# A change to a kernel

A Trainium2 kernel in raw Bass. Each change is traced through the code before it is run; then its result is given, and at the end why.

## The inputs

The reference program's inputs, by name, type and shape:

~~~text
x: float32 [16, 64, 512]
ctx_4096: float32 [16, 64, 512]
pos_BxS2: int32 [16, 64]
mask_BxSxS2_ik0: int32 [16, 64, 64]
L0_xattn_Wq: float32 [64, 64]
L0_xattn_bq: float32 [64]
L0_xattn_Wk: float32 [64, 64]
L0_xattn_bk: float32 [64]
L0_xattn_Wv: float32 [64, 64]
L0_xattn_bv: float32 [64]
L0_xattn_Wo: float32 [64, 64]
L0_xattn_bo: float32 [64]
L0_ffn_gate_w: float32 [512, 8]
L0_ffn_expert_w: float32 [8, 512, 512]
L1_ffn_gate_w: float32 [512, 8]
L1_ffn_up_w: float32 [512, 1024]
L1_ffn_down_w: float32 [1024, 512]
L1_ffn_fc1_w: float32 [512, 256]
L1_ffn_fc2_w: float32 [256, 512]
L1_ffn_expert_w: float32 [256, 256]
L1_ffn_ln_gamma: float32 [512]
L1_ffn_ln_beta: float32 [512]
L2_xattn_Wq: float32 [512, 4096]
L2_xattn_Wk: float32 [512, 1024]
L2_xattn_Wv: float32 [512, 1024]
L2_xattn_Wo: float32 [4096, 512]
L2_ffn_weight: float32 [512, 512]
L2_ffn_bias: float32 [512]
L2_ffn_centroids: float32 [64, 512]
L2_ffn_assignments: int32 [512]
L3_xattn_Wq: float32 [512, 512]
L3_xattn_bq: float32 [512]
L3_xattn_Wk: float32 [512, 512]
L3_xattn_bk: float32 [512]
L3_xattn_Wv: float32 [512, 512]
L3_xattn_bv: float32 [512]
L3_xattn_interference: float32 [16, 4, 4]
L3_xattn_amp: float32 [1]
L3_xattn_Wo: float32 [512, 512]
L3_xattn_bo: float32 [512]
L3_ffn_c1_w: float32 [16, 512]
L3_ffn_c2_w: float32 [1792, 16]
L3_ffn_w1: float32 [1792, 512]
L3_ffn_w2t: float32 [1792, 512]
~~~

## The kernel

This version passes the check below. Parts that the changes do not touch are left out, as marked.

~~~python
from contextlib import ExitStack
import numpy as np
import concourse.bass as bass
from concourse import mybir
F32 = mybir.dt.float32
F32R = mybir.dt.float32r
I32 = mybir.dt.int32
U32 = mybir.dt.uint32
ALU = mybir.AluOpType
ACT = mybir.ActivationFunctionType
AX = mybir.AxisListType.X
P = 128
B, S, D = 16, 64, 512
NT = B * S // P
DC = D // P
N = B * S
HALF = N // 2
EPS = 1e-5
NEG = -1e9
H0, WIN = 8, 16
HD0 = S // H0
PADL = WIN // 2
KW = D + WIN - 1
# ... lines 24 to 30 left out
INTER, BLK, RANK = 1792, 32, 16
NI = INTER // P
def chunked(w):
    k, n = w.shape
    return np.ascontiguousarray(w.reshape(k // P, P, n).transpose(1, 0, 2).reshape(P, -1))
def constants():
    k = np.arange(P)
    parts = {
        "ident": np.eye(P),
# ... lines 40 to 53 left out
    for name, a in parts.items():
        at[name] = (cols, cols + a.shape[1])
        cols += a.shape[1]
# ... lines 57 to 63 left out
def lay_out(i):
# ... lines 65 to 71 left out
    def rows(v):
        return np.broadcast_to(v[None, :], (P, v.shape[0]))
    a = {"x": chunked(x), "c": chunked(c), "ct": chunked(c.T), "const": constants()[0]}
# ... lines 75 to 81 left out
    a["ln1"] = np.concatenate([rows(f["L1_ffn_ln_gamma"]), rows(f["L1_ffn_ln_beta"])], 1)
# ... lines 83 to 87 left out
    a["pos"] = rows(f["pos_BxS2"].reshape(-1))
# ... lines 89 to 91 left out
    a["ffn2"] = np.concatenate([chunked(f["L2_ffn_weight"].T), chunked(f["L2_ffn_centroids"].T),
                                rows(f["L2_ffn_bias"])], 1)
    a["assign"] = rows(f["L2_ffn_assignments"])
# ... lines 95 to 98 left out
    inter = np.broadcast_to(inter, (DC, 4, P // 16, M3, M3)).reshape(DC, P, M3).transpose(1, 0, 2).reshape(P, -1)
    a["small3"] = np.concatenate([f[f"L3_xattn_b{n}"].reshape(DC, P).T for n in "qkv"]
                                 + [inter, rows(f["L3_xattn_amp"]), rows(f["L3_xattn_bo"])], 1)
    c1, c2 = np.zeros((D, 3 * BLK), np.float32), np.zeros((3 * BLK, INTER), np.float32)
    for j in range(3):
        c1[:, j * BLK:j * BLK + RANK] = f["L3_ffn_c1_w"].T
        c2[j * BLK:j * BLK + RANK] = f["L3_ffn_c2_w"].T
    a["c1"], a["c2"] = chunked(c1), c2
    a["w1"] = chunked(f["L3_ffn_w1"].T)
    a["w2"] = chunked(f["L3_ffn_w2t"])
    return {n: np.ascontiguousarray(v) for n, v in a.items()}
X, XT, CT, C, CONST = 0, 4096, 8192, 12288, 16384
CONST_AT = constants()[1]
NCONST = (max(b for _, b in CONST_AT.values()) + 7) // 8 * 8
SMALL = CONST + NCONST
R = (SMALL + 1024 + 7) // 8 * 8
WORDS = 53200
# ... lines 116 to 122 stand in the diff
        self.sem, self.base, self.total = sem, base, total
    def __call__(self, n):
        assert n > 0
        return self.sem, self.base + n
class Machine:
    def __init__(self, nc, ctx, dram, out):
        self.nc, self.ctx, self.dram, self.out = nc, ctx, dram, out
        self.at = (nc.sbuf_base + 31) // 32 * 32
        self.A = self.buf("arena", 0, R)
        self.plain, self.split, self.words = None, None, 0
        self.bank = ctx.enter_context(nc.psum_tensor("banks", [P, 8, 512], F32))
        self.spare, self.fresh = [], 156
        self.vector_self, self.vector_own = self.sem("vector_self"), 0
        self.half_set, self.var_done, self.rstd_done, self.xn_done = (
            self.sem(n) for n in ("half_set", "var_done", "rstd_done", "xn_done"))
        self.turned, self.xt_done = self.sem("turned"), self.sem("xt_done")
    def sem(self, name, total=None):
        if self.fresh:
            self.fresh -= 1
            s = Sem(self.ctx.enter_context(self.nc.semaphore(name)), 0, total)
        else:
            old = self.spare.pop(0)
            s = Sem(old.sem, old.base + old.total, total)
        if total:
            self.spare.append(s)
        return s
# ... lines 149 to 155 left out
    def f(self, at, n, *shape):
        if at < R:
            t = self.A[:, at:at + n]
        elif at < R + self.words:
            t = self.plain[:, at - R:at - R + n]
        else:
            return self.r(at, n, *shape).bitcast(F32)
        return shaped(t, shape)
    def r(self, at, n, *shape):
        at -= R + self.words
        assert at >= 0
        return shaped(self.split[:, at:at + n], shape)
    def const(self, name):
        lo, hi = CONST_AT[name]
        return self.A[:, CONST + lo:CONST + hi]
    def load(self, sp, to, src, sem, part=P):
        sp.dma_start(self.f(to, src.shape[-1])[0:part, :], src).then_inc(sem.sem, 16)
    def own(self, v, ins):
        ins.then_inc(self.vector_self.sem, 1)
        self.vector_own += 1
        v.wait_ge(*self.vector_self(self.vector_own))
    def moments(self, v, norm, t):
        f = self.f
        self.own(v, v.bn_stats(f(STAT + 6 * t, 6), f(X + t * D, D)))
        ins = v.bn_aggr(f(MEAN + 2 * t, 2), f(STAT + 6 * t, 6))
        if t % 4 == 3:
            self.own(v, ins)
            var = f(MEAN + 2 * (t - 3), 8, 4, 2)[:, :, 1]
            v.tensor_scalar(f(RSTD + t - 3, 4), var, EPS, None, ALU.add).then_inc(self.var_done.sem, 1)
# ... lines 185 to 189 left out
    def rsqrt_half(self, g, norm, h):
        f = self.f
        g.wait_ge(*self.var_done(2 * norm + h + 1))
        g.tensor_tensor(f(RSTD + 4 * h, 4), f(RSTD + 4 * h, 4), f(HALVES, 4), ALU.pow).then_inc(self.rstd_done.sem, 1)
    def scale(self, v, norm, xn):
        f = self.f
        for t in range(NT):
            if t % 4 == 0:
                v.wait_ge(*self.rstd_done(2 * norm + t // 4 + 1))
            v.tensor_scalar(f(xn + t * D, D), f(X + t * D, D), f(MEAN + 2 * t, 1), f(RSTD + t, 1), ALU.subtract,
                            ALU.mult).then_inc(self.xn_done.sem, 1)
def mm(pe, dst, lhsT, rhs, k=0, n=1):
    return pe.matmul(dst, lhsT=lhsT, rhs=rhs, start=(k == 0), stop=(k == n - 1))
def mm3(pe, dst, lhsT, rhs, k, n):
    for x, (i, j) in enumerate(((0, 0), (0, 1), (1, 0))):
        s = pe.matmul(dst, lhsT=lhsT[i], rhs=rhs[j], start=(k == 0 and x == 0), stop=(k == n - 1 and x == 2))
    return s
def stay_busy(m, pe, b, n):
    for _ in range(n):
        mm(pe, m.bank[:, b, 0:256], m.const("ident"), m.A[:, CONST:CONST + 256])
def turn4(m, pe, b, src):
    for c in range(DC):
        s = pe.transpose(m.bank[:, b, c * P:(c + 1) * P], src[:, c * P:(c + 1) * P], m.const("ident"))
    return s
def spread(t, count, step, n):
    return bass.AP(t.tensor, t.offset, [list(t.ap[0]), [step, count], [1, n]])
def attn0(m):
    f, A, bank, dram = m.f, m.A, m.bank, m.dram
    m.use("window", 2 * NT * KW + (1 + WIN) * D, 2 * WIN * D)
    K0, V0 = R, R + NT * KW
# ... lines 220 to 244 stand in the diff
    for what, t in todo:
        if what == "k" and t < 5:
            place[what, t] = t
        elif what == "q" and t in Q_BANK:
            place[what, t] = Q_BANK[t]
        else:
            place[what, t], ring = 5 + ring % 3, ring + 1
    cuts = [slice(c * P, (c + 1) * P) for c in range(4)]
    scale0 = HD0 ** -0.5
    bias0 = f(W0 + 4 * P, 4)
    dots = f(DOTS, WIN * D, WIN, D)
    hi, lo = m.r(ATT, WIN * D, WIN, D), m.r(ATT + WIN * D, WIN * D, WIN, D)
    def over_w(at, cut):
        return f(at, D)[:, cut].unsqueeze(1).broadcast_to([P, WIN, P])
    def sync(sp):
        m.load(sp, W0, dram["w0"], w0_in)
        for h in range(2):
            m.load(sp, C + h * 2048, dram["c"][:, h * 2048:(h + 1) * 2048], c_in[h])
        for h in range(2):
            m.load(sp, X + h * 2048, dram["x"][:, h * 2048:(h + 1) * 2048], x_in[h])
        m.load(sp, CONST, dram["const"], const_in)
    def tensor(pe):
        pe.wait_ge(*w0_in(16))
        for n, (what, t) in enumerate(todo):
# ... lines 269 to 276 left out
            mm(pe, bank[:, b, :], f(W0 + "qkv".index(what) * P, P),
               f((XT if what == "q" else C) + t * D, D)).then_inc(proj_mm.sem, 1)
        pe.wait_ge(*const_in(16))
        pe.wait_ge(*proj_out(24))
        at = CONST + CONST_AT["selw"][0] + P - 16
        begun = set()
        for w in range(WIN):
            if w >= 3:
                pe.wait_ge(*max_done(w - 2))
            for t in TURN:
                if t in ON_G:
                    pe.wait_ge(*prod_g(w * 3 + ON_G.index(t) + 1))
                else:
                    pe.wait_ge(*prod_v(w * 3 + [t in ts for ts in ON_V].index(True) + 1))
                sel = A[:, at - 16 * (t % 2):at - 16 * (t % 2) + 32]
                second = (w, t // 2) in begun
                begun.add((w, t // 2))
                pe.matmul(bank[t // 2 * 32:t // 2 * 32 + 32, 5 + w % 3, :], lhsT=sel, rhs=f(PROD + t * D, D),
                          start=not second, stop=second).then_inc(dots_mm.sem, 1)
# ... lines 296 to 335 stand in the diff
                v.wait_ge(*m.rstd_done(t // 4 + 1))
            v.tensor_scalar(f(XT + t * D, D), f(X + t * D, D), f(MEAN + 2 * t, 1), f(RSTD + t, 1), ALU.subtract,
                            ALU.mult).then_inc(m.xn_done.sem, 1)
        def top(w):
            v.wait_ge(*dots_out(w + 1))
            if w:
                v.wait_ge(*max_done(w))
            else:
                v.wait_ge(*pads_set(5))
            v.tensor_tensor(f(TOP, D), bank[:, 5 + w % 3, :], f(TOP, D), ALU.max).then_inc(max_done.sem, 1)
        v.wait_ge(*x_in[0](16))
        for t in range(4):
            m.moments(v, 0, t)
        v.wait_ge(*x_in[1](16))
        m.moments(v, 0, 4)
        for t in range(4):
            scale(t)
        for t in range(5, NT):
            m.moments(v, 0, t)
        for t in range(4, NT):
            scale(t)
        v.wait_ge(*pads_set(4))
        for w in range(WIN):
            for i, ts in enumerate(ON_V):
                t, n = ts[0], len(ts)
                if w == 0:
                    v.wait_ge(*proj_out(todo.index(("q", ts[-1])) + 1))
                else:
                    v.wait_ge(*dots_mm(NT * (w - 1) + TURN.index(ts[-1]) + 1))
                step = ts[-1] - t
                v.tensor_tensor(spread(f(PROD + t * D, D), n, step * D, D), bank[:, Q_BANK[t]:Q_BANK[t] + n, :],
                                spread(f(K0 + t * KW + w, D), n, step * KW, D), ALU.mult).then_inc(prod_v.sem, 1)
                if i == 1 and w:
                    top(w - 1)
        top(WIN - 1)
# ... lines 371 to 417 stand in the diff
        for at in (K0, V0):
            kv = f(at, NT * KW, NT, KW)
            g.memset(kv[:, :, 0:PADL], 0.0).then_inc(pads_set.sem, 1)
            g.memset(kv[:, :, PADL + D:KW], 0.0).then_inc(pads_set.sem, 1)
        g.memset(f(TOP, D), -3e38).then_inc(pads_set.sem, 1)
        m.rsqrt(g, 0)
        g.wait_ge(*pads_set(4))
        for w in range(WIN):
            for t in ON_G:
                if w == 0:
                    g.wait_ge(*proj_out(todo.index(("q", t)) + 1))
                else:
# ... lines 430 to 455 stand in the diff
        act.wait_ge(*w0_in(16))
        for n, (what, t) in enumerate(todo):
            act.wait_ge(*proj_mm(n + 1))
            b = bank[:, place[what, t], :]
            if what == "q":
                to = b if t in Q_BANK else f(XT + t * D, D)
            else:
                to = f((K0 if what == "k" else V0) + t * KW + PADL, D)
            j = "qkv".index(what)
            act.activation(to, b, ACT.Identity, bias=bias0[:, j:j + 1]).then_inc(proj_out.sem, 1)
        for w in range(WIN):
            act.wait_ge(*dots_mm(NT * (w + 1)))
            act.activation(f(DOTS + w * D, D), bank[:, 5 + w % 3, :], ACT.Copy).then_inc(dots_out.sem, 1)
        act.activation(seltr[:, :], f(CONST + CONST_AT["selt"][0], NT * P), ACT.Copy).then_inc(selt_done.sem, 1)
        for c, cut in enumerate(cuts):
# ... lines 471 to 477 stand in the diff
def gate_rows(m, act, mm_sem, mm_at, out_sem, to):
    for h in range(2):
        act.wait_ge(*mm_sem(mm_at + h + 1))
        act.activation(m.f(to + h * HALF, HALF)[0:E0, :], m.bank[0:E0, 4 + h, :], ACT.Copy).then_inc(out_sem.sem, 1)
def gate_turn(m, pe, rows_done, turned, to):
    pe.wait_ge(*rows_done(2))
    for t in range(NT):
        s = pe.transpose(m.bank[:, 7, t * E0:(t + 1) * E0], m.f(to + t * P, P)[0:E0, :], m.const("ident")[0:E0, 0:E0])
    s.then_inc(turned.sem, 1)
def ffn0(m):
    f, r, A, bank, dram = m.f, m.r, m.A, m.bank, m.dram
    LOT = DC * D
    XN, WREP = R, R + 4096
    GATE = R + 4096 + 128
    LOG = GATE + 32
    TOP8, IDX, TMP = LOG + 64, LOG + 128, LOG + 192
# ... lines 494 to 501 left out
    ghi, glo, gate_mm, rows_done, gate_turned = (
        m.sem(f"ffn0_{n}", k) for n, k in (("ghi", 1), ("glo", 1), ("gate_mm", 2), ("rows", 2), ("gturned", 1)))
# ... lines 504 to 523 left out
    def tensor(pe):
# ... lines 525 to 538 left out
        for e in range(E0):
            pe.wait_ge(*elo(e + 1))
            for t in range(NT):
                if e:
                    pe.wait_ge(*x_done((e - 1) * NT + t + 1))
                elif t == 7:
# ... lines 545 to 548 left out
    def vector(v):
        v.wait_ge(*start)
        m.scale(v, 1, XN)
        for t in range(NT):
            v.wait_ge(*m.xt_done(t + 1))
            v.tensor_tensor(xs[1][:, :, t * P:(t + 1) * P], bank[:, t % 4, :].rearrange("p (c n) -> p c n", c=DC),
                            xs[0][:, :, t * P:(t + 1) * P].bitcast(F32), ALU.subtract).then_inc(xlo.sem, 1)
        v.wait_ge(*ghi(1))
        v.tensor_tensor(r(GS + 32, 32), f(GATE, 32), r(GS, 32).bitcast(F32), ALU.subtract).then_inc(glo.sem, 1)
# ... lines 558 to 566 left out
        v.tensor_tensor(f(TMP, NT), top[:, :, 1], top[:, :, 0], ALU.subtract).then_inc(gap_done.sem, 1)
        v.wait_ge(*frac_done(1))
        m.own(v, v.tensor_scalar(f(TMP + 8, NT), f(TMP, NT), 1.0, None, ALU.add))
        m.own(v, v.reciprocal(f(TMP + 8, NT), f(TMP + 8, NT)))
        m.own(v, v.tensor_tensor(f(TMP, NT), f(TMP, NT), f(TMP + 8, NT), ALU.mult))
# ... lines 572 to 574 left out
        for j, weight in ((0, TMP + 8), (1, TMP)):
            m.own(v, v.tensor_tensor(pick[j], m.const("iota8").unsqueeze(2).broadcast_to([P, E0, NT]),
                                     idx[:, :, j].unsqueeze(1).broadcast_to([P, E0, NT]), ALU.is_equal))
            m.own(v, v.tensor_tensor(pick[j], pick[j], f(weight, NT).unsqueeze(1).broadcast_to([P, E0, NT]), ALU.mult))
        v.tensor_tensor(f(WREP, 64, E0, NT), pick[0], pick[1], ALU.add).then_inc(wrep_done.sem, 1)
# ... lines 580 to 582 left out
        for e in range(E0):
            for t in range(NT):
                v.wait_ge(*expert_mm(e * NT + t + 1))
                x = f(X + t * D, D)
                v.scalar_tensor_tensor(x, bank[:, t, :], f(WREP + e * NT + t, 1), x, ALU.mult, ALU.add).then_inc(x_done.sem, 1)
                if e == E0 - 1:
                    v.wait_ge(*x_done(e * NT + t + 1))
                    m.moments(v, 2, t)
# ... lines 591 to 617 left out
    def pool(g):
        g.wait_ge(*start)
        for e in range(E0):
            g.wait_ge(*ehi(e + 1))
            g.tensor_tensor(r(EXS + e % 2 * 2 * LOT + LOT, LOT), f(STAGED + e % 3 * LOT, LOT),
                            r(EXS + e % 2 * 2 * LOT, LOT).bitcast(F32), ALU.subtract).then_inc(elo.sem, 1)
# ... lines 624 to 630 left out
GATEH, GATEL, LOG1, TOP1, RW1, NMAX1, KSUM1 = (W0 + x for x in (0, 32, 64, 128, 192, 200, 208))
def attn1(m):
    f, A, bank, dram = m.f, m.A, m.bank, m.dram
    KE, XN, KV, KET = R, R + 4096, R + 8192, R + 28672
# ... lines 635 to 637 left out
    ups = [m.buf(f"up1_{n}", at, DC * INT1, F32R) for n, at in (("hi", UPH), ("lo", UP))]
    downs = [m.buf(f"down1_{n}", at, NU1 * D, F32R) for n, at in (("hi", DOWNH), ("lo", DOWN))]
    mixs = [m.buf(f"latent1_{n}", at, DC * D, F32R) for n, at in (("hi", MH), ("lo", ML))]
    gates = [m.buf(f"gate1_{n}", at, DC * E0, F32R) for n, at in (("hi", GATEH), ("lo", GATEL))]
# ... lines 642 to 653 left out
    wide_mm, q_done, o_mm, x_done = (m.sem(f"attn1_{n}", NT) for n in ("wide_mm", "q", "o_mm", "x"))
# ... lines 655 to 660 left out
    def tensor(pe):
# ... lines 662 to 670 left out
        for t in range(NT):
# ... lines 672 to 675 left out
            for c in range(DC):
                s = mm(pe, bank[:, 2 + t % 2, 0:P], f(KET + c * N + t * P, P), f(CT + c * N + t * P, P), c, DC)
            s.then_inc(kv_mm.sem, 1)
        for t in range(NT):
            at = CONST + CONST_AT["selw"][0] + P - 16 - 16 * (t % 2)
            pe.wait_ge(*xe_done(t + 1))
            s = mm(pe, bank[t // 2 * 32:t // 2 * 32 + 32, 4, :], A[:, at:at + 32], f(XN + t * D, D), t % 2, 2)
        s.then_inc(sums_mm.sem, 1)
        pe.wait_ge(*lat_in(16))
        for j in range(NL):
            for k in range(NL):
                s = mm(pe, bank[:, 6 + j, :], f(EXT + k * LAT1 + j * P, P), f(FC2 + k * D, D), k, NL)
            s.then_inc(prod_mm.sem, 1)
        pe.wait_ge(*rsum_done(1))
        def widen(t):
# ... lines 691 to 693 left out
            mm(pe, bank[:, t % 2, :], A[:, at:at + P], f(KE, D)).then_inc(wide_mm.sem, 1)
        def mix(c, k):
            if k == 0 and c >= 2:
                pe.wait_ge(*mix_out(c - 1))
            s = mm(pe, bank[:, 5 - c % 2, :], f(FC1T + k * D + c * P, P), f(PROD1 + k * D, D), k, NL)
# ... lines 699 to 703 left out
        for t in range(NT):
# ... lines 705 to 709 left out
            mm(pe, bank[:, 6 + t % 2, :], f(KV + t * P, P), f(XN + t * D, D)).then_inc(o_mm.sem, 1)
            mix(t // NL, t % NL)
    def vector(v):
        v.wait_ge(*ke_done(NT))
        m.own(v, v.reciprocal(f(KSUM, NT), f(KSUM, NT)))
        v.wait_ge(*m.rstd_done(2 * 2 + 2))
        m.own(v, v.tensor_tensor(f(NBIAS, NT), f(MEAN, 2 * NT, NT, 2)[:, :, 0], f(RSTD, NT), ALU.mult))
        v.tensor_scalar(f(NBIAS, NT), f(NBIAS, NT), -1.0, None, ALU.mult).then_inc(nbias_done.sem, 1)
        for t in range(NT):
            v.wait_ge(*kv_mm(t + 1))
            v.scalar_tensor_tensor(f(KV + t * P, P), bank[:, 2 + t % 2, 0:P], f(KSUM + t, 1), m.const("block8"),
                                   ALU.mult, ALU.mult).then_inc(kv_done.sem, 1)
        v.wait_ge(*sums_mm(1))
        v.reciprocal(f(KE, D), bank[:, 4, :]).then_inc(rsum_done.sem, 1)
        def query(t):
            v.wait_ge(*wide_mm(t + 1))
            xq = f(XN + t * D, D)
            v.tensor_tensor(xq, xq, bank[:, t % 2, :], ALU.mult).then_inc(q_done.sem, 1)
        query(0)
        for t in range(NT):
# ... lines 730 to 732 left out
            x = f(X + t * D, D)
            v.tensor_tensor(x, bank[:, 6 + t % 2, :], x, ALU.add).then_inc(x_done.sem, 1)
            v.wait_ge(*x_done(t + 1))
            m.moments(v, 3, t)
    def scalar(act):
# ... lines 738 to 742 left out
        for t in range(NT):
            act.activation(f(XN + t * D, D), f(X + t * D, D), ACT.Exp, scale=f(RSTD + t, 1),
# ... lines 745 to 751 left out
        for hi, at, done in ((ups[0], UP, up_hi), (downs[0], DOWN, down_hi)):
            for k in range(4):
                act.activation(hi[:, k * 1024:(k + 1) * 1024], f(at + k * 1024, 1024), ACT.Copy).then_inc(done.sem, 1)
# ... lines 755 to 761 left out
    def pool(g):
        def low_of(pair, at, done, out, k):
            cut = slice(k * 1024, (k + 1) * 1024)
            g.wait_ge(*done(k + 1))
            g.tensor_tensor(pair[1][:, cut], f(at + k * 1024, 1024), pair[0][:, cut].bitcast(F32),
                            ALU.subtract).then_inc(out.sem, 1)
# ... lines 768 to 770 left out
        g.tensor_tensor(gates[1][:, :], f(GATE, DC * E0), gates[0][:, :].bitcast(F32), ALU.subtract).then_inc(gate_lo.sem, 1)
        for k in range(4):
            low_of(downs, DOWN, down_hi, down_lo, k)
        for c in range(DC):
            if c >= 2:
                m.rsqrt_half(g, 3, c - 2)
            cut = slice(c * D, (c + 1) * D)
            g.wait_ge(*mix_hi(c + 1))
            g.tensor_tensor(mixs[1][:, cut], f(MIXF + c % 2 * D, D), mixs[0][:, cut].bitcast(F32),
                            ALU.subtract).then_inc(mix_lo.sem, 1)
    m.end = x_done(NT)
    return tensor, vector, scalar, pool, sync
def ffn1(m):
    f, bank, dram = m.f, m.bank, m.dram
# ... lines 785 to 787 left out
    xs = [shaped(m.buf(f"x1_{n}", at, DC * N, F32R)[:, :], (DC, N)) for n, at in (("hi", XT), ("lo", R))]
# ... lines 789 to 792 left out
    gate_mm, rows_done, gate_turned, rw_done = (
        m.sem(f"ffn1_{n}", k) for n, k in (("gate_mm", 2), ("rows", 2), ("gturned", 1), ("rw", 1)))
# ... lines 795 to 887 left out
    def vector(v):
        v.wait_ge(*start)
        def scale(t):
# ... lines 891 to 894 left out
            v.tensor_scalar(f(XN + t % 4 * D, D), f(X + t * D, D), f(MEAN + 2 * t, 1), f(RSTD + t, 1), ALU.subtract,
                            ALU.mult).then_inc(m.xn_done.sem, 1)
        def x_low(t):
            v.wait_ge(*m.xt_done(8 + t + 1))
            v.tensor_tensor(xs[1][:, :, t * P:(t + 1) * P], bank[:, t % 4, :].rearrange("p (c n) -> p c n", c=DC),
                            xs[0][:, :, t * P:(t + 1) * P].bitcast(F32), ALU.subtract).then_inc(xlo.sem, 1)
# ... lines 901 to 907 left out
        def square(n):
            v.wait_ge(*relu_out(n + 1))
            sq = f(SQ[n % 2], HALF)
            v.tensor_tensor(sq, sq, bank[:, n % 4, :], ALU.mult).then_inc(sq_out.sem, 1)
# ... lines 912 to 918 left out
        v.tensor_tensor(f(RW, NT), top[:, :, 0], top[:, :, 1], ALU.add).then_inc(rw_done.sem, 1)
        for n in range(1, NU1):
            square(n)
        def total(t):
# ... lines 923 to 925 left out
            v.tensor_tensor(y, bank[:, t % 4, :], y, ALU.add).then_inc(ln_var.sem, 1)
# ... lines 927 to 929 left out
            v.tensor_scalar(f(RSTD + t, 1), f(MEAN + 2 * t + 1, 1), EPS, None, ALU.add).then_inc(ln_var.sem, 1)
        def normal(t):
            v.wait_ge(*ln_rstd(t + 1))
            v.tensor_scalar(y_of(t), y_of(t), f(MEAN + 2 * t, 1), f(RSTD + t, 1), ALU.subtract, ALU.mult).then_inc(ln_y.sem, 1)
        def final(t):
# ... lines 935 to 937 left out
            v.tensor_tensor(x, y_of(t), x, ALU.add).then_inc(x_done.sem, 1)
            v.wait_ge(*x_done(t + 1))
            m.moments(v, 4, t)
        def positions():
# ... lines 942 to 947 left out
            v.tensor_tensor(ropes[1][:, :], f(ROPE, 1024), ropes[0][:, :].bitcast(F32), ALU.subtract).then_inc(rope_lo.sem, 1)
# ... lines 949 to 1009 left out
    def pool(g):
        def h_low(n):
            g.wait_ge(*h_hi(n + 1))
            g.tensor_tensor(hs[1][:, n % NU1, :], f(SQ[n % 2], HALF), hs[0][:, n % NU1, :].bitcast(F32),
                            ALU.subtract).then_inc(h_lo.sem, 1)
        def beta(t):
            x = f(X + t * D, D)
            g.tensor_tensor(x, x, f(BETA, D), ALU.add).then_inc(beta_done.sem, 1)
        def rstd(t):
            g.wait_ge(*ln_var(2 * t + 2))
            g.tensor_tensor(f(RSTD + t, 1), f(RSTD + t, 1), f(HALVES, 1), ALU.pow).then_inc(ln_rstd.sem, 1)
        def gamma(t):
            y = y_of(t)
            g.wait_ge(*ln_y(t + 1))
            g.tensor_tensor(y, y, f(LN1, D), ALU.mult).then_inc(ln_g.sem, 1)
# ... lines 1025 to 1056 left out
def attn2(m):
    f, r, bank, dram, nc = m.f, m.r, m.bank, m.dram, m.nc
    STG_Q, STG_O, STG_KV = R, R + 2048, R + 4096
    QT, SC = XT, C + 2048
# ... lines 1061 to 1063 left out
    KT = CONST + CONST_AT["selt"][0]
# ... lines 1065 to 1068 left out
    LQ, LA = DC * QH2 * D2, QH2 * HALF
# ... lines 1070 to 1084 left out
    score_read, sub_done, exp_done, sum_done, att_done, turn_out = (
        m.sem(f"attn2_{n}") for n in ("score_read", "sub", "exp", "sum", "att", "turn_out"))
# ... lines 1087 to 1098 left out
    def group_load(sp, g, lo, hi, to, sem):
        sp.dma_start(f(to, hi - lo), dram["attn2"][g, :, lo:hi]).then_inc(sem.sem, 16)
# ... lines 1101 to 1116 left out
    def tensor(pe):
# ... lines 1118 to 1136 left out
        def k_rows(g, h):
            to = take(("k", g, h, 0))
# ... lines 1139 to 1141 left out
        def q_rows(g, q, h, between=None, pieces=False):
            to = take(("q", g, q, h))
# ... lines 1144 to 1152 left out
        def v_rows(g, h):
            to = take(("v", g, h, 0))
# ... lines 1155 to 1166 left out
        def turn(g, h):
            for k in range(2):
                pe.wait_ge(*att_done(2 * g + h + 1))
# ... lines 1170 to 1177 left out
        def apply(g, h):
            for k in range(2):
                pe.wait_ge(*bank_a(2 * g + h + 1))
                pe.wait_ge(*turn_out(2 * (2 * g + h) + k + 1))
                pair = [take(("a", g, h, 2 * k + b2)) for b2 in range(2)]
                for bp in (2 * k, 2 * k + 1):
                    for b2, to in enumerate(pair):
                        rows = slice(b2 * 64, b2 * 64 + 64)
# ... lines 1186 to 1189 left out
        def output(g, t, h):
            vector_has(pe, ("a", g, h, 1 if t < 2 else 3))
            to = take(("o", g, t, h))
# ... lines 1193 to 1253 left out
    def vector(v):
        v.wait_ge(*start)
        m.scale(v, 4, C)
        for t in range(NT):
            v.wait_ge(*m.xt_done(16 + t + 1))
            v.tensor_tensor(xs[1][:, :, t * P:(t + 1) * P], bank[:, 4 + t % 4, :].rearrange("p (c n) -> p c n", c=DC),
                            xs[0][:, :, t * P:(t + 1) * P].bitcast(F32), ALU.subtract).then_inc(xlo.sem, 1)
            if t == 3:
                v.wait_ge(*wq_hi(1))
                v.tensor_tensor(wqs[1], f(STG_Q, LQ), wqs[0].bitcast(F32), ALU.subtract).then_inc(wq_lo0.sem, 1)
        v.wait_ge(*rope_out(4))
        def rotary_cos(u):
            i, h = at_turn[u], u[2] if u[0] == "k" else u[3]
            v.wait_ge(*rot_copied(i + 1))
            v.tensor_tensor(f(QC + i % 2 * HALF, HALF), bank[:, place(u), :], COS[:, h * HALF:(h + 1) * HALF],
                            ALU.mult).then_inc(bank_v.sem, 1)
        def rotary_add(u):
            i, h = at_turn[u], u[2] if u[0] == "k" else u[3]
            rot, qc = f(ROT + i % 2 * HALF, HALF), f(QC + i % 2 * HALF, HALF)
            if u[0] == "k":
                to = f(KT + h * HALF, HALF)
            else:
                to = f(QT + h * QH2 * HALF, QH2 * HALF, 8, QH2, S)[:, :, u[2], :]
# ... lines 1277 to 1279 left out
            v.tensor_tensor(to, qc, rot, ALU.add).then_inc(rot_add.sem, 1)
# ... lines 1281 to 1283 left out
        def softmax_top(g, h):
# ... lines 1285 to 1287 left out
            rows, top = f(sc, 1024, 16, 64), f(SOFT + 32 * h, 16)
            v.wait_ge(*score_mm(2 * g + h + 1))
            v.tensor_tensor(s4, bank[:, 4:6, :].rearrange("p a (b h k) -> p (a b) h k", b=2, h=2), mk,
                            ALU.mult).then_inc(score_read.sem, 1)
# ... lines 1292 to 1294 left out
            v.tensor_tensor(rows, rows, top.unsqueeze(2).broadcast_to([P, 16, 64]), ALU.subtract).then_inc(sub_done.sem, 1)
        def softmax_sum(g, h):
            rows, tot = f(SC + h * 1024, 1024, 16, 64), f(SOFT + 32 * h + 16, 16)
            v.wait_ge(*exp_done(2 * g + h + 1))
            m.own(v, v.tensor_reduce(tot, rows, axis=AX, op=ALU.add))
            v.reciprocal(tot, tot).then_inc(sum_done.sem, 1)
        def apply_low(g, h, pieces=range(4)):
            for j in pieces:
                u = ("a", g, h, j)
                k, b2 = j // 2, j % 2
                lo, hi = (x[:, :, 2 * k * P:(2 * k + 2) * P].rearrange("p h (b c q) -> p b h c q", b=2, c=2)[:, :, :, b2, :]
                          for x in (ats[1], ats[0]))
                v.wait_ge(*at_hi(8 * g + 4 * h + j + 1))
                v.tensor_tensor(lo, bank[:, place(u), :].rearrange("p (b h q) -> p b h q", b=2, h=QH2),
                                hi.bitcast(F32), ALU.subtract).then_inc(bank_v.sem, 1)
        def output_add(g, t, h):
# ... lines 1311 to 1313 left out
            v.tensor_tensor(x, bank[:, place(u), :], x, ALU.add).then_inc(bank_v.sem, 1)
# ... lines 1315 to 1319 left out
        for g in range(G2):
            nxt = g + 1 < G2
            v.wait_ge(*wo_hi(g + 1))
            v.tensor_tensor(wos[1], f(STG_O, LQ), wos[0].bitcast(F32), ALU.subtract).then_inc(wo_lo.sem, 1)
# ... lines 1324 to 1354 left out
    def scalar(act):
# ... lines 1356 to 1358 left out
        for j, to in ((0, COS), (1, SIN)):
            for h in range(2):
                act.wait_ge(*rope_mm(2 * j + h + 1))
                act.activation(to[:, h * HALF:(h + 1) * HALF], bank[:, 4 + 2 * j + h, :], ACT.Copy).then_inc(rope_out.sem, 1)
# ... lines 1363 to 1375 left out
        def exps(g, h):
            rows = f(SC + h * 1024, 1024)
            act.wait_ge(*sub_done(2 * g + h + 1))
            act.activation(rows, rows, ACT.Exp, scale=scale2).then_inc(exp_done.sem, 1)
# ... lines 1380 to 1387 left out
        def apply_high(g, h):
            for j in range(4):
                u = "a", g, h, j
                k, b2 = j // 2, j % 2
                hi = ats[0][:, :, 2 * k * P:(2 * k + 2) * P].rearrange("p h (b c q) -> p b h c q", b=2, c=2)[:, :, :, b2, :]
# ... lines 1393 to 1429 left out
    def pool(g_):
        def rotary(u):
# ... lines 1432 to 1434 left out
            g_.tensor_tensor(rot, rot, SIN[:, h * HALF:(h + 1) * HALF], ALU.mult).then_inc(rot_sin.sem, 1)
        def divide(g, h):
            rows, tot = f(SC + h * 1024, 1024, 16, 64), f(SOFT + 32 * h + 16, 16)
            g_.wait_ge(*sum_done(2 * g + h + 1))
            g_.tensor_tensor(rows, rows, tot.unsqueeze(2).broadcast_to([P, 16, 64]), ALU.mult).then_inc(att_done.sem, 1)
# ... lines 1440 to 1442 left out
        for g in range(G2):
# ... lines 1444 to 1449 left out
            if nxt:
                g_.wait_ge(*wq_hi(g + 2))
                for lo in (0, LQ // 2):
                    cut = slice(lo, lo + LQ // 2)
                    g_.tensor_tensor(wqs[1][:, cut], f(STG_Q, LQ)[:, cut], wqs[0][:, cut].bitcast(F32),
                                     ALU.subtract).then_inc(wq_lo.sem, 1)
# ... lines 1456 to 1467 left out
MIX, SI, BVB = R + 11296, R + 8736, R + 6144
def ffn2(m):
    f, bank, dram = m.f, m.bank, m.dram
    WT, CENT, XN = R + 12288, C + 2048, R + 19456
# ... lines 1472 to 1476 left out
    ahot_done, dots_mm, sub_done, exp_done = (
        m.sem(f"ffn2_{n}") for n in ("ahot", "dots_mm", "sub", "exp"))
# ... lines 1479 to 1491 left out
    def tensor(pe):
# ... lines 1493 to 1521 left out
        mm(pe, bank[:, 5, :], f(QSEL + 32, P)[0:NCL, :], f(AHOT, D)[0:NCL, :]).then_inc(rsel_mm.sem, 1)
        for t in range(3, NT):
            dense(t)
    def vector(v):
# ... lines 1526 to 1533 left out
        v.tensor_scalar(f(AHOT, D), f(ASG, D), m.const("posid")[:, 0:1], None, ALU.is_equal).then_inc(ahot_done.sem, 1)
# ... lines 1535 to 1541 left out
            v.tensor_tensor(mix, mix, m.const("ident"), ALU.add)
# ... lines 1543 to 1548 left out
        m.own(v, v.tensor_reduce(top8, b7, axis=AX, op=ALU.max))
        v.tensor_tensor(dt, b7, wide8, ALU.subtract).then_inc(sub_done.sem, 1)
        v.wait_ge(*exp_done(1))
        m.own(v, v.tensor_reduce(top8, dt, axis=AX, op=ALU.add))
# ... lines 1553 to 1556 left out
        m.own(v, v.tensor_reduce(top8, dt, axis=AX, op=ALU.max))
        v.wait_ge(*count_mm(1))
        m.own(v, v.tensor_scalar(f(QSEL + 16, 1)[0:NCL, :], bank[0:NCL, 6, 0:1], 0.0, None, ALU.is_gt))
        v.tensor_scalar(f(QSEL + 32, P)[0:NCL, :], f(ONES, P)[0:NCL, :], f(QSEL + 16, 1)[0:NCL, :], None,
                        ALU.mult).then_inc(csel_done.sem, 1)
        def with_bias(t):
# ... lines 1563 to 1565 left out
            v.tensor_tensor(f(YS[t % 2], D), bank[:, t % 4, :], f(CENT + DC * NCL, D), ALU.add).then_inc(y_done.sem, 1)
        with_bias(0)
        for t in range(NT):
# ... lines 1569 to 1572 left out
            v.scalar_tensor_tensor(x, f(YS[t % 2], D), f(QSEL + t, 1), x, ALU.mult, ALU.add).then_inc(x_done.sem, 1)
            v.wait_ge(*x_done(t + 1))
            m.moments(v, 6, t)
    def scalar(act):
# ... lines 1577 to 1581 left out
        act.wait_ge(*sub_done(1))
        act.activation(f(DT, 512), f(DT, 512), ACT.Exp, scale=10.0).then_inc(exp_done.sem, 1)
        act.wait_ge(*rsel_mm(1))
        act.activation(f(RSEL, D), bank[:, 5, :], ACT.Copy).then_inc(rsel_done.sem, 1)
    def pool(g):
        m.rsqrt(g, 5)
        g.wait_ge(*rsel_done(1))
        for t in range(NT):
            y = f(YS[t % 2], D)
            g.wait_ge(*y_done(t + 1))
            g.tensor_tensor(y, y, f(RSEL, D), ALU.mult).then_inc(sel_done.sem, 1)
# ... lines 1593 to 1597 left out
def attn3(m):
    f, A, bank, dram = m.f, m.A, m.bank, m.dram
    BQK, BKM, BVS = R + 8760, R + 8768, R + 6656
    FW = {"k": R + 24576, "q": R + 26624, "v": R + 28672}
    KX, QT, VN, OT, XN = R + 12288, R + 16384, C, R + 20480, R + 20480
# ... lines 1603 to 1613 left out
    zero_set, vx_done, score_mm, score_read, exp_done = (
# ... lines 1615 to 1638 left out
    def tensor(pe):
# ... lines 1640 to 1644 left out
        for i, w in enumerate("vkq"):
            for c in range(DC):
# ... lines 1647 to 1649 left out
                for T in range(DC):
                    to, mix = bank[:, 4 + n % 4, T * P:(T + 1) * P], f(MIX + T * P, P)
                    if w == "v":
                        to, mix = to.rearrange("p (h m d) -> p h m d", h=4, m=M3), by_state(MIX + T * P)
# ... lines 1654 to 1692 left out
        def score(j):
# ... lines 1694 to 1700 left out
            for p in range(2):
                for b2 in range(2):
                    b = 4 * u + 2 * p + b2
                    for h in range(4):
                        rows = slice(32 * h, 32 * h + 32)
# ... lines 1706 to 1708 left out
        def turn(j, h):
            pe.wait_ge(*exp_done(j + 1))
# ... lines 1711 to 1770 left out
    def vector(v):
# ... lines 1772 to 1774 left out
        v.tensor_tensor(f(BKM, 16, DC, M3), f(BQK + 4, DC).unsqueeze(2).broadcast_to([P, DC, M3]),
                        m.const("is_m").unsqueeze(1).broadcast_to([P, DC, M3]), ALU.mult).then_inc(mask_bias.sem, 1)
        for t in range(NT):
            v.wait_ge(*vn_mm(t + 1))
            v.tensor_tensor(f(VN + t * D, D), bank[:, t, :], f(BVS, D), ALU.add).then_inc(vn_out.sem, 1)
        def top(j):
# ... lines 1781 to 1788 left out
            v.tensor_tensor(pr, scores, top.unsqueeze(2).broadcast_to([P, 32, S]), ALU.subtract).then_inc(score_read.sem, 1)
        def divide(j):
            T, u = j // UN, j % UN
            v.wait_ge(*o_mm(j + 1))
            v.reciprocal(f(INV, 256), bank[:, 6, 256:512]).then_inc(inv_done.sem, 1)
            v.wait_ge(*inv_done(j + 1))
            v.tensor_tensor(f(OT + T * N + u * 256, 256), bank[:, 6, 0:256], f(INV, 256), ALU.mult).then_inc(ot_done.sem, 1)
# ... lines 1796 to 1803 left out
    def scalar(act):
# ... lines 1805 to 1827 left out
        def exps(j):
            pr = f(PR[j], 2048)
            act.wait_ge(*score_read(j + 1))
            act.activation(pr, pr, ACT.Exp, scale=scale3).then_inc(exp_done.sem, 1)
# ... lines 1832 to 1862 left out
    def pool(g):
        g.memset(f(ONE, 64), 0.0).then_inc(zero_set.sem, 1)
        for t in range(NT):
            x = f(X + t * D, D)
            g.wait_ge(*m.xn_done(40 + t + 1))
            g.tensor_tensor(x, x, f(SM3 + 29, D), ALU.add).then_inc(bo_done.sem, 1)
# ... lines 1869 to 1893 left out
def ffn3(m):
    f, bank, dram = m.f, m.bank, m.dram
# ... lines 1896 to 1904 left out
    low, lowh = m.buf("low_stacked", XN, N, F32R), m.buf("low_high", XN + 1024, N, F32R)
# ... lines 1906 to 1913 left out
    hturned, ht_hi, ht_lo, out_mm, x_done = (m.sem(f"ffn3_{n}") for n in ("hturned", "ht_hi", "ht_lo", "out_mm", "x"))
    units = [(t, j, min(D, INTER - j * D)) for t in range(NT) for j in range(4)]
    NU = len(units)
    def sync(sp):
# ... lines 1918 to 1920 left out
        for t in range(NT):
            sp.wait_ge(*x_done(t + 1))
            sp.dma_start(m.out[t * P:(t + 1) * P, :], f(X + t * D, D)).then_inc(stored.sem, 16)
        sp.wait_ge(*stored(16 * NT))
    def tensor(pe):
# ... lines 1926 to 1946 left out
        def inter(u):
# ... lines 1948 to 1950 left out
            mm(pe, bank[:, u % 2, 0:wd], low[0:96, t * P:(t + 1) * P], c2s[0:96, j * D:j * D + wd]).then_inc(inter_mm.sem, 1)
# ... lines 1952 to 1959 left out
        def out(w):
# ... lines 1961 to 1971 left out
            s.then_inc(out_mm.sem, 1)
# ... lines 1973 to 2007 left out
    def vector(v):
        v.wait_ge(*c1_hi(1))
        v.tensor_tensor(c1s[1][:, :], f(C1S, DC * 96), c1s[0][:, :].bitcast(F32), ALU.subtract).then_inc(c1_lo.sem, 1)
        def add_wo(t):
# ... lines 2012 to 2014 left out
            v.tensor_tensor(x, bank[:, t % 4, :], x, ALU.add).then_inc(wo_add.sem, 1)
            v.wait_ge(*wo_add(t + 1))
            m.moments(v, 7, t)
        def scale(t):
            if t % 4 == 0:
                v.wait_ge(*m.rstd_done(2 * 7 + t // 4 + 1))
            v.tensor_scalar(f(XNS[t], D), f(X + t * D, D), f(MEAN + 2 * t, 1), f(RSTD + t, 1), ALU.subtract,
                            ALU.mult).then_inc(m.xn_done.sem, 1)
        def x_low(t):
            v.wait_ge(*m.xt_done(40 + t + 1))
            v.tensor_tensor(xs[1][:, :, t * P:(t + 1) * P], bank[:, 4 + t % 4, :].rearrange("p (c n) -> p c n", c=DC),
                            xs[0][:, :, t * P:(t + 1) * P].bitcast(F32), ALU.subtract).then_inc(xlo.sem, 1)
# ... lines 2027 to 2037 left out
        v.tensor_tensor(c2s[32:64, :], f(C2, INTER)[32:64, :], c2h[32:64, :].bitcast(F32),
                        ALU.subtract).then_inc(c2_lo.sem, 1)
        for t in range(4, NT):
            scale(t)
        def low_part(h):
            v.wait_ge(*low_hi(h + 1))
            v.tensor_tensor(low[64:96, h * HALF:(h + 1) * HALF], bank[64:96, 7 * h, :],
                            lowh[64:96, h * HALF:(h + 1) * HALF].bitcast(F32), ALU.subtract).then_inc(low_lo.sem, 1)
        def pick(u):
# ... lines 2047 to 2050 left out
            rows = bank[:, u % 2, 0:wd].rearrange("p (n k) -> p n k", k=BLK)
            v.wait_ge(*inter_mm(u + 1))
            m.own(v, v.tensor_reduce(tops, rows, axis=AX, op=ALU.max))
            v.tensor_tensor(blocks, rows, tops.unsqueeze(2).broadcast_to([P, nb, BLK]), ALU.is_equal).then_inc(inter_read.sem, 1)
        def mask(w):
# ... lines 2056 to 2066 left out
            v.scalar_tensor_tensor(f(HS + w % 2 * D, wd), bank[:, 2 + w % 2, 0:wd], 0.0, eq,
                                   ALU.max, ALU.mult).then_inc(h_read.sem, 1)
        def h_low(w):
            wd = units[w][2]
            cut = slice(w % 2 * D, w % 2 * D + wd)
            v.wait_ge(*ht_hi(w + 1))
            if w >= 2:
                v.wait_ge(*out_mm(w - 1))
            v.tensor_tensor(hts[1][:, cut], bank[:, 4 + w % 2, 0:wd], hts[0][:, cut].bitcast(F32),
                            ALU.subtract).then_inc(ht_lo.sem, 1)
# ... lines 2077 to 2096 left out
    def scalar(act):
# ... lines 2098 to 2108 left out
        def w2_high(j):
            lo, hi = j * 4 * D, min(K2, (j + 1) * 4 * D)
# ... lines 2111 to 2114 left out
        for rows in (slice(0, 32), slice(64, 96)):
# ... lines 2116 to 2125 left out
        def low_high(h):
            act.wait_ge(*low_mm(h + 1))
            cut = slice(h * HALF, (h + 1) * HALF)
# ... lines 2129 to 2133 left out
        for w in range(NU):
            wd = units[w][2]
            cut = slice(w % 2 * D, w % 2 * D + wd)
# ... lines 2137 to 2142 left out
    def pool(g):
# ... lines 2144 to 2147 left out
        def w2_low(k):
            lo, hi = k * D, (k + 1) * D
# ... lines 2150 to 2194 left out
~~~

## The check

Each version is built for the chip and then run in the instruction-level simulator with its race detector on. The run must end, and the outputs must be finite and agree with the reference within bounds. A version can fail by a data race, a semaphore race, a deadlock, NaN or inf, wrong values, a read of memory that it has not written, or a refusal by the build. The simulator fills memory that was never written with NaN and refuses most reads of bytes that still belong to an earlier tile.

## Change 1, to the kernel above

~~~diff
--- before.py
+++ after.py
@@ -116,7 +116,7 @@
 STAT, MEAN, RSTD, HALVES, NBIAS, W0 = SMALL, SMALL + 48, SMALL + 64, SMALL + 72, SMALL + 80, SMALL + 96
 SOFT = SMALL + 960
 def shaped(t, shape):
-    names = "abcd"[:len(shape)]
+    names = "abc"[:len(shape)]
     return t.rearrange(f"p ({' '.join(names)}) -> p {' '.join(names)}", **dict(zip(names, shape))) if shape else t
 class Sem:
     def __init__(self, sem, base=0, total=None):
@@ -220,25 +220,27 @@
     TOP, PROD = V0 + NT * KW, CT
     DOTS = TOP + D
     ATT = DOTS + WIN * D
-    SUM, MOM = PROD + 2048, W0 + 520
-    SLOTS = [K0 + 1024 * i for i in range(4)] + [XT + 1024 * i for i in range(4)]
-    CUT = D // 2
+    SLOTS, SUM = [DOTS + j * 2 * D for j in range(8)] + [K0 + j * 2 * D for j in range(4)], PROD + 2048
+    sizes = (4, 2, 2, 4, 2, 2)
+    groups = [(p * WIN + sum(sizes[:i]), n) for p in range(4) for i, n in enumerate(sizes)]
+    sums = [(first, pair) for first, size in groups for pair in (((0, 1), (2, 3), (0, 2)) if size == 4 else ((0, 1),))]
+    summed = {first + pair[1]: n for n, (first, pair) in enumerate(sums)}
+    last_sum = {first: n for n, (first, pair) in enumerate(sums)}
     seltr = m.buf("selt_split", CT, NT * P, F32R)
     w0_in, const_in = m.sem("w0_in", 16), m.sem("const_in", 16)
     x_in, c_in = [m.sem(f"x_in{h}", 16) for h in range(2)], [m.sem(f"c_in{h}", 16) for h in range(2)]
     pads_set, proj_mm, proj_out = (m.sem(n, k) for n, k in (("pads_set", 5), ("proj_mm", 24), ("proj_out", 24)))
     prod_v, prod_g, dots_mm, dots_out, max_done = (
         m.sem(n, k) for n, k in (("prod_v", 48), ("prod_g", 48), ("dots_mm", 128), ("dots_out", 16), ("max", 16)))
-    sub_done, exp_done, sum_mm, sum_done, hi_done = (
-        m.sem(n, 4) for n in ("sub", "exp0", "sum_mm", "sum_done", "att_hi"))
-    att_v, att_g, low_v, low_g = (m.sem(n, 2) for n in ("att_v", "att_g", "att_low_v", "att_low_g"))
+    sub_done, exp_done, sum_mm, sum_done, att_done, hi_done, low_done = (
+        m.sem(n, 4) for n in ("sub", "exp0", "sum_mm", "sum_done", "att", "att_hi", "att_low"))
     selt_done, wide_mm, av_done, pair_done, out_mm = (
-        m.sem(n, k) for n, k in (("selt_done", 1), ("wide_mm", 64), ("av_done", 64), ("pair_done", 32), ("out0_mm", 32)))
+        m.sem(n, k) for n, k in (("selt_done", 1), ("wide_mm", 64), ("av_done", 64), ("pair_done", len(sums)), ("out0_mm", len(groups))))
     add_done = m.sem("add0_done", NT)
     ON_V, ON_G = ((0, 2), (4, 6), (7,)), (1, 3, 5)
     Q_BANK = {0: 0, 2: 1, 4: 2, 6: 3, 7: 4}
     TURN = (0, 2, 1, 4, 6, 3, 7, 5)
-    SUM_BANK = (0, 1, 6, 7)
+    PAIRS = ((0, 2), (1, 3), (4, 6), (5, 7))
     todo = ([("k", t) for t in range(NT)] + [("v", t) for t in range(4)] + [("q", t) for t in range(NT)]
             + [("v", t) for t in range(4, NT)])
     place, ring = {}, 0
@@ -296,40 +298,37 @@
         for c, cut in enumerate(cuts):
             pe.wait_ge(*exp_done(c + 1))
             for w in range(WIN):
-                s = mm(pe, bank[:, SUM_BANK[c], 0:P], m.const("ident"), dots[:, w, cut], w, WIN)
+                s = mm(pe, bank[:, c, 0:P], m.const("ident"), dots[:, w, cut], w, WIN)
             s.then_inc(sum_mm.sem, 1)
-        stay_busy(m, pe, 4, 10)
+        stay_busy(m, pe, 7, 22)
         pe.wait_ge(*selt_done(1))
-        pe.wait_ge(*sum_done(2))
-        pe.wait_ge(*low_v(2))
+        pe.wait_ge(*low_done(4))
         def to_out(k):
-            p = k // 8
-            pe.wait_ge(*pair_done(k + 1))
-            if k == 8:
-                pe.wait_ge(*sum_done(4))
-            if k % 8 == 0 and p >= 2:
+            first, size = groups[k]
+            p, i = k // len(sizes), k % len(sizes)
+            pe.wait_ge(*pair_done(last_sum[first] + 1))
+            if i == 0 and p >= 2:
                 pe.wait_ge(*add_done(2 * (p - 1)))
-            for i in range(2):
-                s = mm(pe, bank[:, 4 + p % 2 * 2 + i, :], f(W0 + 3 * P, P), f(SLOTS[2 * k % 8] + i * D, D), k % 8, 8)
+            for x in range(2):
+                s = mm(pe, bank[:, 4 + p % 2 * 2 + x, :], f(W0 + 3 * P, P), f(SLOTS[first % 12] + x * D, D), i, len(sizes))
             s.then_inc(out_mm.sem, 1)
+        due = [first + size - 1 + (6 if size == 4 else 4) for first, size in groups]
         for n in range(4 * WIN):
-            half, q, w = n // (2 * WIN), n // WIN % 2, n % WIN
+            p, w = n // WIN, n % WIN
             if n >= 2:
                 pe.wait_ge(*av_done(n - 1))
-            if n == 2 * WIN:
-                pe.wait_ge(*low_g(2))
-            for i in range(2):
-                for x, part in enumerate((hi, lo)):
-                    for j in range(2):
-                        t = 4 * q + 2 * j + i
-                        rows = slice(t // 2 * 32, t // 2 * 32 + 32)
-                        s = pe.matmul(bank[:, n % 2 * 2 + j, i * CUT:(i + 1) * CUT], lhsT=seltr[rows, t * P:(t + 1) * P],
-                                      rhs=part[rows, w, half * CUT:(half + 1) * CUT], start=x == 0, stop=x == 1)
+            for x, part in enumerate((hi, lo)):
+                for i, t in enumerate(PAIRS[p]):
+                    rows = slice(t // 2 * 32, t // 2 * 32 + 32)
+                    s = pe.matmul(bank[:, n % 2 * 2 + i, :], lhsT=seltr[rows, t * P:(t + 1) * P], rhs=part[rows, w, :],
+                                  start=x == 0, stop=x == 1)
             s.then_inc(wide_mm.sem, 1)
-            if n % 2 and n >= 5:
-                to_out((n - 5) // 2)
-        to_out(30)
-        to_out(31)
+            for k in range(len(groups)):
+                if due[k] == n:
+                    to_out(k)
+        for k in range(len(groups)):
+            if due[k] >= 4 * WIN:
+                to_out(k)
     def vector(v):
         def scale(t):
             if t % 4 == 0:
@@ -371,47 +370,40 @@
         v.wait_ge(*max_done(WIN))
         for cut in cuts:
             v.tensor_tensor(dots[:, :, cut], dots[:, :, cut], over_w(TOP, cut), ALU.subtract).then_inc(sub_done.sem, 1)
-        def inverse(c):
+        def divide(c):
             v.wait_ge(*sum_mm(c + 1))
-            v.reciprocal(f(SUM, D)[:, cuts[c]], bank[:, SUM_BANK[c], 0:P]).then_inc(sum_done.sem, 1)
-        for c in range(2):
-            inverse(c)
+            v.reciprocal(f(SUM, D)[:, cuts[c]], bank[:, c, 0:P]).then_inc(sum_done.sem, 1)
             v.wait_ge(*sum_done(c + 1))
-            v.tensor_tensor(dots[:, :, cuts[c]], dots[:, :, cuts[c]], over_w(SUM, cuts[c]), ALU.mult).then_inc(att_v.sem, 1)
-        for c in range(2):
+            v.tensor_tensor(dots[:, :, cuts[c]], dots[:, :, cuts[c]], over_w(SUM, cuts[c]), ALU.mult).then_inc(att_done.sem, 1)
+        def low(c):
             v.wait_ge(*hi_done(c + 1))
             v.tensor_tensor(lo[:, :, cuts[c]], dots[:, :, cuts[c]], hi[:, :, cuts[c]].bitcast(F32),
-                            ALU.subtract).then_inc(low_v.sem, 1)
-        inverse(2)
-        inverse(3)
+                            ALU.subtract).then_inc(low_done.sem, 1)
+        divide(0)
+        for c in range(1, 4):
+            divide(c)
+            low(c - 1)
+        low(3)
         def add(p):
-            half, q = p // 2, p % 2
-            v.wait_ge(*out_mm(8 * (p + 1)))
-            for i in range(2):
-                x = f(X + (4 * q + 2 * i) * D, 2 * D, 2, D)[:, :, half * CUT:(half + 1) * CUT]
-                v.scalar_tensor_tensor(x, bank[:, 4 + p % 2 * 2 + i, :].rearrange("p (t n) -> p t n", t=2),
-                                       bias0[:, 3:4], x, ALU.add, ALU.add).then_inc(add_done.sem, 1)
-            for i in range(4):
-                t = 4 * q + i
-                v.wait_ge(*add_done(2 * p + i // 2 + 1))
-                ins = v.bn_stats(f(MOM + 12 * t + 6 * half, 6), f(X + t * D + half * CUT, CUT))
-                if half:
-                    m.own(v, ins)
-                    ins = v.bn_aggr(f(MEAN + 2 * t, 2), f(MOM + 12 * t, 12))
-            if half:
-                m.own(v, ins)
-                v.tensor_scalar(f(RSTD + 4 * q, 4), f(MEAN + 8 * q, 8, 4, 2)[:, :, 1], EPS, None,
-                                ALU.add).then_inc(m.var_done.sem, 1)
+            v.wait_ge(*out_mm(len(sizes) * (p + 1)))
+            for i, t in enumerate(PAIRS[p]):
+                x = f(X + t * D, D)
+                v.scalar_tensor_tensor(x, bank[:, 4 + p % 2 * 2 + i, :], bias0[:, 3:4], x, ALU.add,
+                                       ALU.add).then_inc(add_done.sem, 1)
+            for i, t in enumerate(PAIRS[p]):
+                v.wait_ge(*add_done(2 * p + i + 1))
+                m.moments(v, 1, t)
         for n in range(4 * WIN):
-            half, q, w = n // (2 * WIN), n // WIN % 2, n % WIN
+            p, w = n // WIN, n % WIN
             v.wait_ge(*wide_mm(n + 1))
-            if n >= 8:
-                v.wait_ge(*out_mm((n - 8) // 2 + 1))
-            v.tensor_tensor(f(SLOTS[n % 8], 1024, 4, CUT), bank[:, n % 2 * 2:n % 2 * 2 + 2, :].rearrange(
-                "p b (t n) -> p (b t) n", t=2), spread(f(V0 + 4 * q * KW + half * CUT + w, CUT), 4, KW, CUT),
-                ALU.mult).then_inc(av_done.sem, 1)
-            if w == 7 and n >= WIN:
-                add(n // WIN - 1)
+            if n - 12 in summed:
+                v.wait_ge(*pair_done(summed[n - 12] + 1))
+            elif n >= 12:
+                v.wait_ge(*out_mm([first for first, size in groups].index(n - 12) + 1))
+            v.tensor_tensor(f(SLOTS[n % 12], 2 * D, 2, D), bank[:, n % 2 * 2:n % 2 * 2 + 2, :],
+                            spread(f(V0 + PAIRS[p][0] * KW + w, D), 2, 2 * KW, D), ALU.mult).then_inc(av_done.sem, 1)
+            if w == 7 and p:
+                add(p - 1)
         add(3)
     def pool(g):
         g.memset(f(HALVES, NT), -0.5).then_inc(m.half_set.sem, 1)
@@ -430,26 +422,14 @@
                     g.wait_ge(*dots_mm(NT * (w - 1) + TURN.index(t) + 1))
                 g.tensor_tensor(f(PROD + t * D, D), f(XT + t * D, D), f(K0 + t * KW + w, D),
                                 ALU.mult).then_inc(prod_g.sem, 1)
-        def divide(c):
-            g.wait_ge(*sum_done(c + 1))
-            g.tensor_tensor(dots[:, :, cuts[c]], dots[:, :, cuts[c]], over_w(SUM, cuts[c]), ALU.mult).then_inc(att_g.sem, 1)
-        def low(c):
-            g.wait_ge(*hi_done(c + 1))
-            g.tensor_tensor(lo[:, :, cuts[c]], dots[:, :, cuts[c]], hi[:, :, cuts[c]].bitcast(F32),
-                            ALU.subtract).then_inc(low_g.sem, 1)
-        for k in range(2 * WIN):
-            a, b = f(SLOTS[2 * k % 8], 1024), f(SLOTS[2 * k % 8 + 1], 1024)
-            g.wait_ge(*av_done(2 * k + 2))
-            g.tensor_tensor(a, a, b, ALU.add).then_inc(pair_done.sem, 1)
-            if k == 1:
-                divide(2)
-            if k == 5:
-                divide(3)
-            if k == 8:
-                low(2)
-            if k == 12:
-                low(3)
-            if k == 28:
+        for n, (first, (to_step, other_step)) in enumerate(sums):
+            to, other = (f(SLOTS[(first + x) % 12], 2 * D) for x in (to_step, other_step))
+            if (to_step, other_step) == (0, 2):
+                g.wait_ge(*pair_done(n))
+            else:
+                g.wait_ge(*av_done(first + other_step + 1))
+            g.tensor_tensor(to, to, other, ALU.add).then_inc(pair_done.sem, 1)
+            if n == len(sums) - 6:
                 m.rsqrt_half(g, 1, 0)
         m.rsqrt_half(g, 1, 1)
     def scalar(act):
@@ -471,7 +451,7 @@
             act.wait_ge(*sub_done(c + 1))
             act.activation(dots[:, :, cut], dots[:, :, cut], ACT.Exp, scale=scale0).then_inc(exp_done.sem, 1)
         for c, cut in enumerate(cuts):
-            act.wait_ge(*(att_v(c + 1) if c < 2 else att_g(c - 1)))
+            act.wait_ge(*att_done(c + 1))
             act.activation(hi[:, :, cut], dots[:, :, cut], ACT.Copy).then_inc(hi_done.sem, 1)
     m.end = add_done(NT)
     return tensor, vector, scalar, pool, sync
~~~

### Trace

1. The diff, hunk by hunk.
 - `shaped`: letters cut from "abcd" to "abc".
 - Setup: `MOM`, `CUT`, `SUM_BANK` go. `SLOTS` becomes 12 slots of 1024 words (8 in DOTS, 4 in K0). New `sizes`, `groups`, `sums`, `summed`, `last_sum`, `PAIRS`. `att_done` and `low_done` replace `att_v`, `att_g`, `low_v`, `low_g`. New totals for `pair_done` and `out_mm`.
 - tensor: sums go to banks 0-3, warm-up to bank 7 (22 matmuls), wide products per tile pair with 512 columns, outputs scheduled by `due`.
 - vector: all four `divide` and `low` cuts; `add` by tile pairs with `m.moments`; new slot waits.
 - pool: pair and quad sums only, with `rsqrt_half` after sum 34.
 - scalar: `hi` waits on `att_done(c + 1)`.

2. `shaped`. Does a printed call pass four dims? `f(QT + ..., QH2 * HALF, 8, QH2, S)` passes three, `f(WREP, 64, E0, NT)` two, `f(BKM, 16, DC, M3)` two, and the new `f(SLOTS[..], 2 * D, 2, D)` two. No printed call passes four. Callers in left-out lines cannot be checked, so a residue stays.

3. Space and overlap. K and V take 8*527 = 4216 words each, TOP 512, DOTS 8192: 17136, equal to the first size in `m.use`. Eight DOTS slots are 8192 words exactly. Four K0 slots end at 4096, below 4216. The slots overlap neither V0, TOP nor ATT.

4. Tables. Offsets per p are 0, 4, 6, 8, 12, 14, giving 24 groups. Sums per p are 3+1+1+3+1+1 = 10, 40 in all. `pair_done` totals 40 and pool increments 40 times; `out_mm` totals 24 with 24 `to_out` calls; `att_done`, `hi_done`, `low_done` get 4 each. A reused semaphore starts at `old.base + old.total`, so exact totals matter, and they hold. Two fewer semaphores are taken here: 7 stand where 9 stood. A later reuse gets the same old semaphore as before, or one allocated up to two places earlier, never a later one. Exact later pairings lie in left-out lines.

5. Softmax sums. Can banks 0-3 still be read as queries? `pe.wait_ge(*exp_done(c + 1))` follows `sub_done`, which follows `max_done(WIN)`, which follows `dots_out(16)`, hence all `dots_mm` and all product reads. No. Warm-up in bank 7: its last readers are `top(14)` and dots copy 14 (5+14%3 = 7), both before `exp_done(4)`. `const_in` was awaited earlier. Each matmul starts its own group and nothing reads the result; the later bank 7 use begins with `start` on the same engine.

6. Vector `divide` and `low`. Order: divide 0, divide 1, low 0, divide 2, low 1, divide 3, low 2, low 3. `divide(c)` needs only `sum_mm(c + 1)`, which needs only the exponentials. `low(c)` needs `hi_done(c + 1)`, which needs `att_done(c + 1)`, incremented earlier on this queue. No cycle. The reciprocal to multiply dependence has `sum_done(c + 1)`.

7. PE start. The removed `sum_done` waits covered banks 6 and 7, formerly holding sums. Banks 0-3 now hold sums and receive the wide products. `low_done(4)` implies `hi_done(4)`, hence all four reciprocals, so the reuse is ordered, and so are reads of `hi` and `lo`. `selt_done(1)` covers `seltr`.

8. Wide products. For n=0: p=0, tiles 0 and 2, rows 0-31 and 32-63, banks 0 and 1. Could two row tiles meet in one bank, a case the Trainium skill (PSUM) calls a collision? Each bank gets one tile per n, `hi` with start then `lo` on the same rows. Bank 0 next comes at n=2 after `av_done(1)`, the completed read of n=0. At n=32 (tiles 4 and 6, rows 64-95 and 96-127) `av_done(31)` covers n=30. The whole-bank start clears no other live group.

9. Vector products at n: `bank[:, n%2*2 : n%2*2+2, :]` is [P,2,512] with one PSUM input; the other operand is `spread(..., 2, 2 * KW, D)`, tiles t and t+2, matching PAIRS. The last word is for p=3, w=15: 7*527+15+511 = 4215, inside V. Writing slot 0 over DOTS at n=0: `wide_mm(1)` comes after `low_done(4)`, so every read of dots has finished. The K0 slots at n=8..11 follow all products by step 5.

10. Slot reuse. n=12: 0 is a group start, so wait `out_mm(1)`. n=13: `summed[1]`=0, `pair_done(1)`. n=14: `summed[2]`=2, `pair_done(3)`; the (0,2) sum is the last reader of slot 2. n=15: `pair_done(2)`. n=16: 4 is a start, `out_mm(2)`. Middle n=32: 20 is a start, group 7 (first 20), `out_mm(8)`. Last n=63: 51 is 48+3, sum 31, `pair_done(32)`. Every earlier reader is awaited, and pool's writes to a group-start slot precede PE's read through `pair_done`.

11. Pool sums. Pair (0,1) at first=0 waits `av_done(2)`, (2,3) waits `av_done(4)`, and (0,2) waits `pair_done(2)`, both inputs complete. The Trainium skill (GPSIMD) asks for a semaphore wait where a Pool instruction reads what another core wrote; here cores read their own partitions and the wait is present anyway.

12. Output schedule. `due` per p is 9, 9, 11, 17, 17, 19 plus 16p, nondecreasing in k, so `out_mm` counts in k order. Deadlock question: vector at n=12 needs `out_mm(1)`, issued after wide n=9, which needs `av_done(8)`. `to_out(0)` needs `pair_done(3)`, which needs `av_done(4)`. At n=20 `out_mm(4)` is issued after wide 17. Group size 4 leaves three steps of margin, size 2 leaves seven. The tail with due of 64 or more is k=21, 22, 23 (65, 65, 67), all issued after the loop. No cycle.

13. Output banks. p=0 uses 4 and 5, p=1 6 and 7, p=2 4 and 5 after `add_done(2)`, p=3 6 and 7 after `add_done(4)`. `add(1)` runs at n=39 and needs `out_mm(12)`, due 35; `to_out(18)` is due 57. `add(p)` waits `out_mm(6*(p+1))` and reads bank 4+p%2*2+i for `PAIRS[p][i]`, matching the slot half `x`.

14. Moments out of order. `add(1)` does tiles 1 then 3, after 0 and 2 in `add(0)`; `add(3)` does 5 then 7. The `t % 4 == 3` branch therefore runs last in each half. Is the unsignalled `bn_aggr` of tile 0 visible? The own-wait on tile 3's `bn_aggr` follows it on the strict FIFO queue, with many waits between. `var_done` reaches 3 then 4.

15. Pool `rsqrt_half(g, 1, 0)` after sum 34 waits `var_done(3)`, given by `add(1)` at n=39, while sum 34 itself needs `av_done(56)`. Half 1 comes after all sums, so `out_mm(24)` never depends on it.

16. End of phase. `add_done` gets 2 x 4 = 8, matching `m.end`. The eighth add follows `out_mm(24)`, so slots and banks are drained. DOTS now stays live until then; the next phase's printed vector and pool code opens on `start`, whose assignment is left out.

17. Weighing. No fault follows from a printed line. The riskiest new access is the slot overwrite at n of 12 or more, closed by the `summed` / `out_mm` waits of step 10; next is slot writes over DOTS, closed by `low_done(4)`. Residues are a hidden four-dim `shaped` call and semaphore pairings. The forecast is a pass.

Verdict before the run: it passes the check (chance of passing: 83 in 100).

### Result

The version passed the check. It also gave the right result on a Trainium2 chip.

## Why change 1 passed

A near version failed with a data race:

~~~text
RaceCondition: Single-core race (core 0)
READ(window_50) without proper synchronization with prior op WRITE(window_50) which is Pool instruction #62, but this READ is only synchronized with Pool instructions through #61.
Prior Instruction I-1522 :  PL TensorTensor wait:S[av_done]>=2 out=[dt.float32@window_50_set+8944:[[17136, 128], [1, 1024]]] in=[dt.float32@window_50_set+8944:[[17136, 128], [1, 1024]], dt.float32@window_50_set+9968:[[17136, 128], [1, 1024]]] op=AluOpType.add  update:S[pair_done]++1
[cut]
~~~

From that version to this one:

~~~diff
--- before.py
+++ after.py
@@ -425,5 +425,8 @@
         for n, (first, (to_step, other_step)) in enumerate(sums):
             to, other = (f(SLOTS[(first + x) % 12], 2 * D) for x in (to_step, other_step))
-            g.wait_ge(*av_done(first + other_step + 1))
+            if (to_step, other_step) == (0, 2):
+                g.wait_ge(*pair_done(n))
+            else:
+                g.wait_ge(*av_done(first + other_step + 1))
             g.tensor_tensor(to, to, other, ALU.add).then_inc(pair_done.sem, 1)
             if n == len(sums) - 6:
~~~

The easiest place to break is the second level of Pool's additions. Each group of four is summed as `((0, 1), (2, 3), (0, 2))`; the third addition reads what the first two wrote on Pool itself. The printed `if (to_step, other_step) == (0, 2): g.wait_ge(*pair_done(n))` orders it. For the first group n is 2, so the wait is `pair_done(2)`: both pair sums have completed.

The near version waited there on `av_done(first + other_step + 1)`, that is `av_done(3)`, which counts only Vector products. Its message names the writer, Pool #62, with `av_done>=2`, output at 8944 and inputs at 8944 and 9968. Since `DOTS` begins at 4216 + 4216 + 512 = 8944, that is the sum of slots 0 and 1. The reader is cut off; it is likely the third sum, whose wait reaches no increment of a Pool sum (the message has it synchronized with Pool only through #61).

The deciding rule is the message's: a read must be synchronized with the earlier Pool write, and Pool's own queue order does not count. The Trainium skill (GPSIMD) states the hazard only where a different core wrote the partitions; these operands share their start and all 128 partitions, so that hazard does not apply. The near version on a chip is not run.

The trace in hindsight. Step 11 decided it: it set `pair_done(2)` against both inputs of the (0,2) sum, which is the line the near version lacked. Step 17 ranked the slot overwrite as riskiest, while the near run broke at step 11's wait. The recounted sums, waits, due values, banks and slot offsets agree with the code. One sentence of step 7 is wrong without effect on the verdict: of the two removed waits only `sum_done(4)` covered banks 6 and 7, while `sum_done(2)` covered banks 0 and 1, since `SUM_BANK` was (0, 1, 6, 7); `low_done(4)` covers all four sums now. The doubts of steps 2, 4 and 16 rested on left-out lines (a hidden call of `shaped` with four dims, later semaphore pairings, the next phase's `start`); the pass settles them for the check, and the chip result agrees.

To carry over. To order them when pairwise sums on Pool become a tree, check that each addition which reads earlier Pool sums has a wait that covers those sums (here on `pair_done`, the semaphore they increment) or an explicit drain of Pool before it, and not only a wait on the producer of the leaves.
